# A change to a kernel

A Trainium2 kernel in Tile. Each change is traced through the code before it is run; then its result is given, and at the end why.

## The inputs

From the reference program:

~~~python
kernel_name = 'mk_perceiver_d2_seqx_r4_6a7776'
~~~

The reference program's inputs, by name, type and shape:

~~~text
x: float32 [16, 64, 256]
ctx_1024: float32 [16, 1024, 256]
L0_xattn_Wq: float32 [256, 16, 64]
L0_xattn_bq: float32 [16, 64]
L0_xattn_Wk: float32 [256, 16, 64]
L0_xattn_bk: float32 [16, 64]
L0_xattn_Wv: float32 [256, 16, 64]
L0_xattn_bv: float32 [16, 64]
L0_xattn_Wo: float32 [16, 64, 256]
L0_xattn_bo: float32 [256]
L0_attn_wq: float32 [256, 64]
L0_attn_bq: float32 [64]
L0_attn_wqc: float32 [64, 128]
L0_attn_bqc: float32 [128]
L0_attn_wqr: float32 [256, 128]
L0_attn_bqr: float32 [128]
L0_attn_wkv: float32 [256, 64]
L0_attn_bkv: float32 [64]
L0_attn_wkr: float32 [256, 128]
L0_attn_bkr: float32 [128]
L0_attn_wkc: float32 [64, 128]
L0_attn_bkc: float32 [128]
L0_attn_wv: float32 [64, 256]
L0_attn_bv: float32 [256]
L0_attn_wo: float32 [256, 256]
L0_attn_bo: float32 [256]
L0_ffn_theta: float32 [256, 256]
L0_ffn_phi: float32 [256, 256]
L0_ffn_theta_noise: float32 [256, 256]
L0_ffn_phi_noise: float32 [256, 256]
L1_xattn_gamma_x: float32 [256]
L1_xattn_beta_x: float32 [256]
L1_xattn_gamma_l: float32 [256]
L1_xattn_beta_l: float32 [256]
L1_xattn_Wq: float32 [256, 512]
L1_xattn_Wkv: float32 [256, 1024]
L1_xattn_Wo: float32 [512, 256]
L1_attn_Wq: float32 [256, 1024]
L1_attn_Wk: float32 [256, 1024]
L1_attn_Wv: float32 [256, 1024]
L1_attn_Wpost: float32 [1024, 256]
L1_ffn_Wr: float32 [256, 8]
L1_ffn_W1: float32 [8, 256, 1024]
L1_ffn_W2: float32 [8, 1024, 256]
~~~

## The kernel

This version passes the check below. Parts that the changes do not touch are left out, as marked.

~~~python
from contextlib import ExitStack
import concourse.bass as bass
import concourse.tile as tile
from concourse import mybir
from concourse.masks import make_identity
from concourse._compat import with_exitstack
F32 = mybir.dt.float32
AF = mybir.ActivationFunctionType
ALU = mybir.AluOpType
AX = mybir.AxisListType
P = 128
B, M, D = 16, 64, 256
NTOK = B * M
NT = NTOK // P
NC = D // P
N = 1024
NKT = N // P
EPS = 1e-5
MASKED = -3.0e38
TWO_PI = 6.283185307179586
ROUND = 12582912.0
# ... lines 22 to 28 stand in the diff
NROWB = 2048
A_WQ, A_WKV, A_WQR, A_WQRS, A_WKR, A_WKRS = 0, 64, 128, 256, 384, 512
K2_COS, K2_SIN, K2_CAUSAL, K2_HEAD, K2_HALF = 0, 64, 128, 192, 200
NK2 = 456
K6_TRI, K6_IOTA, K6_COL, K6_DESC, K6_SEL = 0, 128, 256, 257, 265
NK6 = 1289
@with_exitstack
def kernel_body(
    ctx: ExitStack,
# ... lines 38 to 65 left out
):
    nc = tc.nc
    glob = ctx.enter_context(tc.tile_pool(name="glob", bufs=1))
    small = ctx.enter_context(tc.tile_pool(name="small", bufs=4))
    ps = ctx.enter_context(tc.tile_pool(name="ps", bufs=3, space=bass.MemoryType.PSUM))
    xs = glob.tile([P, NT, D], F32, tag="xs", name="xs")
    ident = glob.tile([P, P], F32, tag="ident", name="ident")
    cols = glob.tile([P, NCOL], F32, tag="cols", name="cols")
    eps = glob.tile([P, 1], F32, tag="eps", name="eps")
    cstat = glob.tile([P, B * NKT, 2], F32, tag="cstat", name="cstat")
    cshift, crstd = cstat[:, :, 0], cstat[:, :, 1]
    def bank(shape, name):
        return ps.tile(shape, F32, tag="p", name=name)
    def copy(n, dst, src):
        if n % 2:
            nc.scalar.copy(dst, src)
        else:
            nc.vector.tensor_copy(dst, src)
    def load_weight(pool, w, name):
        t = pool.tile([P, w.shape[0] // P, w.shape[1]], F32, tag="w", name=name)
        nc.gpsimd.dma_start(out=t, in_=w.rearrange("(c p) n -> p c n", p=P))
        return t
# ... lines 88 to 99 stand in the diff
            nc.vector.tensor_scalar(
                dst[:, t, :], src[:, t, :], mv[:, t, 0:1], rstd[:, t : t + 1],
                ALU.subtract, ALU.mult,
            )
    def turn_tile(pool, xn, key, gain=None, shift=None):
        hT = pool.tile([P, NC, P], F32, tag="hT", name=f"hT_{key}")
        pt = bank([P, NC, P], f"lnT_{key}")
        for c in range(NC):
            nc.tensor.transpose(pt[:, c, :], xn[:, 0, c * P : (c + 1) * P], ident)
        if gain is None:
            nc.vector.tensor_copy(hT, pt)
        else:
            for c in range(NC):
                nc.scalar.activation(
                    hT[:, c, :], pt[:, c, :], AF.Identity,
                    bias=cols[:, shift + c : shift + c + 1],
                    scale=cols[:, gain + c : gain + c + 1],
                )
        return hT
    def project_tile(dst, w, w0, m, hT):
        for c in range(NC):
            nc.tensor.matmul(
                dst, lhsT=w[:, c, w0 : w0 + m], rhs=hT[:, c, :],
                start=(c == 0), stop=(c == NC - 1),
            )
    def soft_exp(pool, s, n, key):
        nmax = small.tile([P, 1], F32, tag="nmax", name=f"nmax_{key}")
        nc.vector.tensor_reduce(nmax, s, AX.X, ALU.max, negate=True)
        pr = pool.tile([P, n], F32, tag="pr", name=f"pr_{key}")
        total = small.tile([P, 1], F32, tag="total", name=f"total_{key}")
        nc.scalar.activation(pr, s, AF.Exp, bias=nmax, scale=1.0, accum_out=total)
        return pr, total
    def soft_norm(pr, total, key):
        inv = small.tile([P, 1], F32, tag="inv", name=f"inv_{key}")
        nc.vector.reciprocal(inv, total)
        nc.vector.tensor_scalar(pr, pr, inv, None, ALU.mult)
    wpool = ctx.enter_context(tc.tile_pool(name="wbig", bufs=4))
    stc = ExitStack()
    cpool = stc.enter_context(tc.tile_pool(name="ctx", bufs=6))
    stx = ExitStack()
# ... lines 140 to 147 stand in the diff
        nc.sync.dma_start(
            out=t,
            in_=context[b, h * 512 : (h + 1) * 512, :].rearrange("(t p) d -> p t d", p=P),
        )
# ... lines 152 to 157 stand in the diff
    make_identity(nc, ident)
# ... lines 159 to 166 stand in the diff
    aw2 = side.tile([64, 512], F32, tag="aw2", name="aw2")
    awo = side.tile([P, NC, D], F32, tag="awo", name="awo")
    wcs = side.tile([P, NC, 2, D], F32, tag="wcs", name="f_wcs")
    wqb = side.tile([P, NC, 16], F32, tag="wqb", name="x_wqb")
    bqk = side.tile([P, 16], F32, tag="bqk", name="x_bqk")
# ... lines 172 to 224 stand in the diff
    head = k2[:, K2_HEAD : K2_HEAD + 8].unsqueeze(2).broadcast_to([P, 8, 64])
    def small_stages(t):
        v = {}
        def norm(key):
            v["xn"] = a_one.tile([P, 1, D], F32, tag="xn", name=f"xn_{key}_{t}")
            layer_norm(a_one, xs[:, t : t + 1, :], v["xn"], f"{key}_{t}", 1)
        def turn(key):
            v["hT"] = turn_tile(a_one, v["xn"], f"{key}_{t}")
        def project():
            hT = v["hT"]
# ... lines 235 to 248 left out
            qT = a_one.tile([P, 2, P], F32, tag="qT", name=f"a_qT_{t}")
            kT = a_one.tile([P, 2, P], F32, tag="kT", name=f"a_kT_{t}")
# ... lines 251 to 287 left out
            v["oT"] = a_one.tile([P, 2, P], F32, tag="oT", name=f"a_oT_{t}")
# ... lines 289 to 300 left out
            pr = a_two.tile([P, 8, 64], F32, tag="pr", name=f"a_pr_{t}_{g}")
            nc.vector.scalar_tensor_tensor(pr, sc, 0.25, causal, ALU.mult, ALU.add)
            mx = small.tile([P, 8], F32, tag="mx", name=f"a_mx_{t}_{g}")
# ... lines 304 to 308 left out
            sm = small.tile([P, 8], F32, tag="sm", name=f"a_sm_{t}_{g}")
# ... lines 310 to 313 left out
        def self_turn(g):
            pr = v.pop(("pr", g))
            pt = bank([P, 4, P], f"a_pt_{t}_{g}")
            for j in range(4):
                nc.tensor.transpose(
                    pt[:, j, :], pr[:, 2 * j : 2 * j + 2, :].rearrange("p h k -> p (h k)"), ident
                )
            v["pT", g] = a_one.tile([P, 4, P], F32, tag="pT", name=f"a_pT_{t}_{g}")
            nc.scalar.copy(v["pT", g], pt)
        def self_attend(g):
            pT = v.pop(("pT", g))
            po = bank([P, P], f"a_po_{t}_{g}")
            for u in range(2):
                for j in range(4):
                    f0 = g * P + 32 * j
                    nc.tensor.matmul(
                        po[32 * j : 32 * j + 32, 64 * u : 64 * u + 64],
                        lhsT=v["vm"][:, u, f0 : f0 + 32], rhs=pT[:, j, 64 * u : 64 * u + 64],
                        start=True, stop=True,
                    )
            nc.scalar.copy(v["oT"][:, g, :], po)
# ... lines 335 to 370 left out
    st = ExitStack()
    two = st.enter_context(tc.tile_pool(name="x_two", bufs=2))
    one = st.enter_context(tc.tile_pool(name="x_one", bufs=1))
    ps_s = st.enter_context(tc.tile_pool(name="x_ps_s", bufs=2, space=bass.MemoryType.PSUM))
    ps_o = st.enter_context(tc.tile_pool(name="x_ps_o", bufs=1, space=bass.MemoryType.PSUM))
    NPAIR = 8
    NSTEP = B * NPAIR
    PER_TILE = 2 * NPAIR
    ctxT, qT, qk, kb, pT, acc, pct, oT, probs = {}, {}, {}, {}, {}, {}, {}, {}, {}
    def queries(t, g):
        if g == 0:
            qT[t] = one.tile([P, NPAIR, P], F32, tag="qT", name=f"x_qT_{t}")
        pq = bank([P, 4, P], f"x_pq_{t}_{g}")
        for j in range(4):
            i = 4 * g + j
            for c in range(NC):
                nc.tensor.matmul(
                    pq[:, j, :], lhsT=wq1[:, c, i * P : (i + 1) * P],
                    rhs=hT_x[t][:, c, :],
                    start=(c == 0), stop=(c == NC - 1),
                )
        for j in range(4):
            i = 4 * g + j
            nc.vector.tensor_scalar(
                qT[t][:, i, :], pq[:, j, :], cols[:, C_XBQ + i : C_XBQ + i + 1], 0.125,
                ALU.add, ALU.mult,
            )
    def key_bias(t):
        kb[t] = two.tile([P, 2, NPAIR], F32, tag="kb", name=f"x_kb_{t}")
        pb = bank([P, NPAIR, 2], f"x_pb_{t}")
        for c in range(NC):
            nc.tensor.matmul(
                pb, lhsT=hT_x[t][:, c, :], rhs=wqb[:, c, :],
                start=(c == 0), stop=(c == NC - 1),
            )
        b3 = bqk.rearrange("p (i h) -> p i h", h=2)
        for u in range(2):
            for h in range(2):
                at = slice(64 * u, 64 * u + 64)
                nc.vector.tensor_tensor(
                    kb[t][64 * h : 64 * h + 64, u, :], pb[at, :, h], b3[at, :, h], ALU.add
                )
    def absorb(t, g):
        if g == 0:
            qk[t] = two.tile([P, NC, 2, 16, M], F32, tag="qk", name=f"x_qk_{t}")
        pa = [bank([P, 2, NC, P], f"x_pa_{t}_{g}_{h}") for h in range(2)]
        for j in range(2):
            i = 2 * g + j
            for c in range(NC):
                for h in range(2):
                    r = slice(64 * h, 64 * h + 64)
                    nc.tensor.matmul(
                        pa[h][:, j, c, :], lhsT=wkT1[r, i, c * P : (c + 1) * P],
                        rhs=qT[t][r, i, :], start=True, stop=True,
                    )
        for h in range(2):
            for j in range(2):
                i = 2 * g + j
                copy(
                    h, qk[t][:, :, :, 2 * i + h, :],
                    pa[h][:, j].rearrange("p c (u q) -> p c u q", q=M),
                )
    def turn_context(b, g):
        if g == 0:
            ctxT[b] = two.tile([P, NC, N], F32, tag="ctxT", name=f"ctxT_{b}")
        h, c = g // 2, g % 2
        src = ctx_tiles[b][h]
        pt = bank([P, 4, P], f"ctxT_{b}_{g}")
# ... lines 439 to 448 stand in the diff
        sc = ps_s.tile([P, N], F32, tag="s", name=f"x_s_{s}")
        for n in range(2):
            for c in range(NC):
                nc.tensor.matmul(
                    sc[:, n * 512 : (n + 1) * 512],
# ... lines 454 to 457 left out
        nmax = small.tile([P, 1], F32, tag="nmax", name=f"nmax_x_{s}")
        nc.vector.tensor_reduce(nmax, sc, AX.X, ALU.max, negate=True)
        add = kb[t][:, u, i : i + 1]
        shift = small.tile([P, 1], F32, tag="shift", name=f"shift_x_{s}")
        nc.vector.scalar_tensor_tensor(shift, nmax, add, add, ALU.subtract, ALU.add)
        pr = two.tile([P, N], F32, tag="pr", name=f"pr_x_{s}")
        total = small.tile([P, 1], F32, tag="total", name=f"total_x_{s}")
        nc.scalar.activation(pr, sc, AF.Exp, bias=shift, scale=1.0, accum_out=total)
        probs[s] = pr, total
    def turn_probs(s):
        pr, total = probs.pop(s)
# ... lines 469 to 471 left out
            pT[w] = two.tile([P, NKT, 2, P], F32, tag="pT", name=f"x_pT_{w}")
# ... lines 473 to 482 left out
            pct[t] = one.tile([P, NC, 16, P], F32, tag="pct", name=f"x_pct_{t}")
# ... lines 484 to 495 left out
    def values(t, g):
        if g == 0:
            oT[t] = one.tile([P, NPAIR, P], F32, tag="oT", name=f"x_oT_{t}")
        pv = bank([P, 4, P], f"x_pv_{t}_{g}")
# ... lines 500 to 510 left out
        nc.vector.tensor_tensor(
            oT[t][:, 4 * g : 4 * g + 4, :], pv, bv.unsqueeze(2).broadcast_to([P, 4, P]), ALU.add
        )
    def output(t):
        po = bank([P, D], f"x_out_{t}")
        for i in range(NPAIR):
            nc.tensor.matmul(
                po, lhsT=oT[t][:, i, :], rhs=wo1[:, i, :],
                start=(i == 0), stop=(i == NPAIR - 1),
            )
        nc.vector.tensor_tensor(xs[:, t, :], po, xs[:, t, :], ALU.add)
# ... lines 522 to 536 stand in the diff
        if i == 2 and b + 2 < B:
            ctx_tiles[b + 2] = load_ctx(b + 2)
        if s == NSTEP - PER_TILE + 2:
            wkv4 = load_weight(wpool, l_wkv, "wkv4")
            wqo4 = wpool.tile([P, NC, 1024], F32, tag="w", name="wqo4")
# ... lines 542 to 549 left out
            raw = {hh: load_half(cpool, hh // 2, hh % 2, "l_ctx") for hh in range(2)}
        if s == NSTEP - 6:
            raw[2] = load_half(cpool, 1, 0, "l_ctx")
            inverse_std(crstd, crstd)
            nc.vector.scalar_tensor_tensor(
                cshift, cshift, -1.0, crstd, ALU.mult, ALU.mult
            )
        if s + 1 < NSTEP:
            scores(s + 1)
        turn_probs(s)
        if s >= 2:
# ... lines 561 to 572 stand in the diff
                norm_x(t + 1)
                hT_x[t + 1] = turn_tile(x_h, xn_x.pop(t + 1), f"x_{t + 1}")
            elif at in (7, 8):
                queries(t + 1, at - 7)
            elif at == 9:
                key_bias(t + 1)
            elif 10 <= at < 14:
                absorb(t + 1, at - 10)
    assert not pieces
# ... lines 582 to 586 left out
    pieces = small_stages(NT - 1)
    st.close()
    stx.close()
    with ExitStack() as st:
        one = st.enter_context(tc.tile_pool(name="l_one", bufs=1))
        two = st.enter_context(tc.tile_pool(name="l_two", bufs=2))
        prp = st.enter_context(tc.tile_pool(name="l_pr", bufs=3))
        kp = st.enter_context(tc.tile_pool(name="l_k", bufs=10))
        ps_s = st.enter_context(tc.tile_pool(name="l_ps_s", bufs=2, space=bass.MemoryType.PSUM))
        ps_o = st.enter_context(tc.tile_pool(name="l_ps_o", bufs=1, space=bass.MemoryType.PSUM))
        NPAIR = 4
        NSTEP = B * NPAIR
        NHALF = 2 * B
        PER_TILE = 2 * NPAIR
        k4 = wpool.tile([P, 2, N], F32, tag="w", name="k4")
        nc.sync.dma_start(out=k4, in_=k4_in.rearrange("p (u n) -> p u n", u=2))
        spare = wpool.tile([P, 2, 4, D], F32, tag="w", name="l_ctx_spare")
        wq4 = wqo4[:, 0, :].rearrange("p (c n) -> p c n", c=NC)
        wo4 = wqo4[:, 1, :].rearrange("p (c n) -> p c n", n=D)
        eps2 = one.tile([P, 1], F32, tag="eps2", name="l_eps2")
        nc.gpsimd.memset(eps2, EPS * EPS)
        blx = one.tile([P, NC], F32, tag="blx", name="l_blx")
# ... lines 609 to 615 stand in the diff
                b, h = divmod(hh, 2)
                raw[hh] = load_half(cpool, b, h, "l_ctx", spare[:, hh // 4 % 2] if hh % 4 == 3 else None)
        def normalise(qq):
# ... lines 619 to 621 left out
            for k in (2 * g, 2 * g + 1):
                at = 4 * hh + k
# ... lines 624 to 632 left out
                cnT[hh] = two.tile([P, NC, 512], F32, tag="cnT", name=f"l_cnT_{hh}")
# ... lines 634 to 663 left out
                kr2 = kT[b, i, n] = kp.tile([P, 512], F32, tag="kT", name=f"l_kT_{b}_{i}_{n}")
# ... lines 665 to 692 left out
            xn[t] = two.tile([P, D], F32, tag="xn", name=f"l_xn_{t}")
# ... lines 694 to 700 left out
            hT[t] = one.tile([P, 2, NC, P], F32, tag="hT", name=f"hT_l_{t}")
# ... lines 702 to 710 left out
        def queries(t):
            qT[t] = two.tile([P, NPAIR, P], F32, tag="qT", name=f"l_qT_{t}")
            for w, key in ((wq4, "pq"), (wkv4, "pkl")):
                pq = bank([P, NPAIR, P], f"l_{key}_{t}")
                for i in range(NPAIR):
                    for c in range(NC):
                        nc.tensor.matmul(
                            pq[:, i, :], lhsT=w[:, c, i * P : (i + 1) * P], rhs=hT[t][:, 0, c, :],
                            start=(c == 0), stop=(c == NC - 1),
                        )
                if key == "pq":
                    nc.scalar.mul(qT[t], pq, 0.125)
                else:
                    for h in range(2):
                        r = slice(64 * h, 64 * h + 64)
                        copy(h, klat[r, :, h, :], pq[r])
        def latent_values(t):
            vlat[t] = two.tile([P, 512], F32, tag="vlat", name=f"l_vlat_{t}")
            pv = bank([P, 512], f"l_pvl_{t}")
            for c in range(NC):
                nc.tensor.matmul(
                    pv, lhsT=hT[t][:, 1, c, :], rhs=wkv4[:, c, 512:1024],
# ... lines 733 to 735 left out
        plat = [
            one.tile([P, 2 * NPAIR, P], F32, tag=f"plat{k}", name=f"l_plat_{k}") for k in range(2)
# ... lines 738 to 740 left out
        def scores(w):
            b, g = divmod(w, 2)
            t, u = divmod(b, 2)
            at = slice(u * M, (u + 1) * M)
# ... lines 745 to 763 stand in the diff
            total = small.tile([P, 2], F32, tag="total2", name=f"total_l_{w}")
            totall = small.tile([P, 2], F32, tag="totall", name=f"totall_l_{w}")
            prl = two.tile([P, 2, M], F32, tag="prl", name=f"prl_l_{w}")
            pr = []
            for h in range(2):
                one_h = slice(h, h + 1)
                nc.vector.tensor_reduce(nmax[:, one_h], sc[h], AX.X, ALU.max, negate=True)
                nc.vector.tensor_tensor(nmax[:, one_h], nmax[:, one_h], nmaxl[:, one_h], ALU.min)
                pr.append(prp.tile([P, N], F32, tag="pr", name=f"pr_l_{w}_{h}"))
# ... lines 773 to 780 left out
        def turn_probs(s):
# ... lines 782 to 788 left out
                pT[w] = two.tile([P, NKT, 2, P], F32, tag="pT", name=f"l_pT_{w}")
# ... lines 790 to 796 left out
            if h == 1:
# ... lines 798 to 800 left out
                pt = bank([P, 2, M], f"l_ptl_{w}")
                nc.tensor.transpose(
                    pt.rearrange("p j q -> p (j q)"), prl.rearrange("p h k -> p (h k)"), ident
                )
                for e in range(2):
                    copy(
                        e,
                        plat[t % 2][64 * u : 64 * u + 64, :, u * M : (u + 1) * M].rearrange(
                            "p (i h) q -> p i h q", h=2
                        )[:, 2 * g : 2 * g + 2, e, :],
# ... lines 811 to 835 stand in the diff
            for i in range(NPAIR):
                for c in range(NC + 1):
                    for h in range(2):
                        e0 = i * P + 64 * h
                        slot = 4 * (i // 2) + 2 * h + i % 2
                        nc.tensor.matmul(
                            pv[64 * h : 64 * h + 64, i, :],
                            lhsT=wkv4[:, c, 512 + e0 : 576 + e0] if c < NC
                            else vlat[t][:, e0 : e0 + 64],
# ... lines 845 to 883 left out
        for s in range(NSTEP):
# ... lines 885 to 900 left out
            if t + 1 < NT:
# ... lines 902 to 907 left out
                elif at == 5:
                    queries(t + 1)
                elif at == 6:
                    latent_values(t + 1)
        assert not pieces
        for c in range(NC):
            gather(NSTEP // 2 - 1, c)
        values(NT - 1)
        output(NT - 1)
# ... lines 917 to 1071 stand in the diff
        hot = one.tile([P, NT, NE], F32, tag="hot", name="m_hot")
        nc.vector.tensor_reduce(red, pl, AX.X, ALU.max)
        nc.vector.tensor_tensor(prob, pl, each(red), ALU.subtract)
        nc.scalar.activation(prob, prob, AF.Exp)
        nc.vector.tensor_reduce(red, prob, AX.X, ALU.add)
        nc.vector.reciprocal(red, red)
        nc.vector.tensor_tensor(prob, prob, each(red), ALU.mult)
        nc.vector.tensor_reduce(top, prob, AX.X, ALU.max)
# ... lines 1080 to 1085 left out
        pr = bank([P, NT, NE], "m_rank")
        nc.tensor.matmul(pr, lhsT=k6[:, K6_TRI : K6_TRI + P], rhs=flat, start=True, stop=True)
        pn = bank([P, NT, NE], "m_count")
        nc.tensor.matmul(pn, lhsT=ones, rhs=flat, start=True, stop=True)
        before = one.tile([P, NT, NE], F32, tag="before", name="m_before")
# ... lines 1091 to 1167 left out
def _constants(np):
# ... lines 1169 to 1176 left out
    k2 = np.zeros((P, NK2), f)
# ... lines 1178 to 1186 left out
    k6 = np.zeros((P, NK6), f)
# ... lines 1188 to 1191 left out
    for e in range(8):
        k6[e, K6_SEL + e * P : K6_SEL + (e + 1) * P] = 1.0
    return k2, np.ascontiguousarray(k4), k6
def _layout(np, a):
    def columns(v, n):
        v = np.reshape(v, (-1,))
        return v.reshape(n, -1).T
    def tall(v):
        c = np.zeros((P, 1), np.float32)
        c[: v.size, 0] = v
# ... lines 1202 to 1207 stand in the diff
            columns(a["L0_xattn_bv"], 8),
            tall(a["L0_attn_bq"]),
            tall(a["L0_attn_bkv"]),
# ... lines 1211 to 1214 left out
            tall(a["L0_attn_bkr"]),
            tall(swapped(a["L0_attn_bkr"])),
            columns(a["L1_xattn_gamma_l"], 2),
# ... lines 1218 to 1223 stand in the diff
    rows = np.concatenate(
        [
            a["L0_xattn_bo"],
# ... lines 1227 to 1230 left out
    rowsb = np.concatenate(
        [np.reshape(a["L0_xattn_bk"], (-1,)), np.reshape(a["L0_xattn_bq"], (-1,))]
    )[None, :]
    k2, k4, k6 = _constants(np)
# ... lines 1235 to 1300 left out
~~~

## The check

Each version is built for the chip and then run in the instruction-level simulator with its race detector on. The run must end, and the outputs must be finite and agree with the reference within bounds. A version can fail by a data race, a semaphore race, a deadlock, NaN or inf, wrong values, a read of memory that it has not written, or a refusal by the build. The simulator fills memory that was never written with NaN and refuses most reads of bytes that still belong to an earlier tile. Tile gives a tile its slot at its first write; tiles of one tag take their slots in the order in which the code first writes them, while other ready work may be reordered; a deadlock over slots is found when the kernel is built.

## Change 1, to the kernel above

~~~diff
--- before.py
+++ after.py
@@ -22,7 +22,8 @@
 C_XBQ, C_XBV = 0, 8
 C_BQ, C_BKV, C_BQC, C_BKC, C_BQR, C_BQRS, C_BKR, C_BKRS = range(16, 24)
 C_GL, C_BL, C_GX, C_BX = 24, 26, 28, 30
-NCOL = 32
+C_XBK = 32
+NCOL = 48
 R_XBO, R_BV, R_BO = 0, 256, 512
 NROW = 768
 R_XBK, R_XBQ = 0, 1024
@@ -88,12 +89,12 @@
     def inverse_std(dst, var):
         nc.scalar.activation(dst, var, AF.Sqrt, bias=eps, scale=1.0)
         nc.vector.reciprocal(dst, dst)
-    def layer_norm(pool, src, dst, key, n=NT):
+    def layer_norm(pool, src, dst, key, n=NT, at=lambda ins: ins):
         st = pool.tile([P, n, 6], F32, tag="ln_st", name=f"st_{key}")
         mv = pool.tile([P, n, 2], F32, tag="ln_mv", name=f"mv_{key}")
         rstd = pool.tile([P, n], F32, tag="ln_rstd", name=f"rstd_{key}")
         for t in range(n):
-            nc.vector.bn_stats(st[:, t, :], src[:, t, :])
+            at(nc.vector.bn_stats(st[:, t, :], src[:, t, :]))
             nc.vector.bn_aggr(mv[:, t, :], st[:, t, :])
         inverse_std(rstd, mv[:, :, 1])
         for t in range(n):
@@ -140,8 +141,8 @@
     x_h = stx.enter_context(tc.tile_pool(name="x_h", bufs=2))
     early = ExitStack()
     side = early.enter_context(tc.tile_pool(name="side", bufs=1, side="right"))
-    a_one = early.enter_context(tc.tile_pool(name="a_one", bufs=1, side="right"))
-    a_two = early.enter_context(tc.tile_pool(name="a_two", bufs=2, side="right"))
+    prep = ExitStack()
+    sp = prep.enter_context(tc.tile_pool(name="prep", bufs=1, side="right"))
     def load_half(pool, b, h, name, t=None):
         if t is None:
             t = pool.tile([P, 4, D], F32, tag="ctx", name=f"{name}_{b}_{h}")
@@ -152,6 +153,8 @@
         return t
     def load_ctx(b):
         return [load_half(cpool, b, h, "ctx") for h in range(2)]
+    def pin(ins):
+        return tc.keep_in_program_order(ins)
     x3 = x.rearrange("(t p) d -> p t d", p=P)
     nc.sync.dma_start(out=xs[:, 0, :], in_=x3[:, 0, :])
     nc.sync.dma_start(out=cols, in_=cols_in)
@@ -159,8 +162,12 @@
     nc.gpsimd.memset(eps, EPS)
     wq1 = load_weight(wpool, x_wq, "wq1")
     ctx_tiles = {0: load_ctx(0)}
-    wkT1 = load_weight(wpool, x_wk, "wkT1")
+    wkT1 = wpool.tile([P, 8, D], F32, tag="w", name="wkT1")
+    wk3 = x_wk.rearrange("(c p) n -> p c n", p=P)
+    nc.gpsimd.dma_start(out=wkT1[:, 0:4, :], in_=wk3[:, 0:4, :])
+    nc.sync.dma_start(out=wkT1[:, 4:8, :], in_=wk3[:, 4:8, :])
     nc.sync.dma_start(out=xs[:, 1:, :], in_=x3[:, 1:, :])
+    ctx_tiles[1] = load_ctx(1)
     rows = side.tile([P, NROW], F32, tag="rows", name="rows")
     k2 = side.tile([P, NK2], F32, tag="k2", name="k2")
     aw1 = side.tile([P, NC, 640], F32, tag="aw1", name="aw1")
@@ -172,53 +179,50 @@
     xn_x, hT_x = {}, {}
     def norm_x(t):
         xn_x[t] = x_h.tile([P, 1, D], F32, tag="xn_x", name=f"xn_x_{t}")
-        layer_norm(x_h, xs[:, t : t + 1, :], xn_x[t], f"x_{t}", 1)
-    norm_x(0)
-    hT_x[0] = turn_tile(x_h, xn_x.pop(0), "x_0")
-    with tc.tile_pool(name="x_start", bufs=1) as sp:
-        rowsb = sp.tile([P, NROWB], F32, tag="rowsb", name="rowsb")
-        nc.gpsimd.dma_start(out=rowsb, in_=rowsb_in.broadcast_to([P, NROWB]))
-        wv1 = load_weight(wpool, x_wv, "wv1")
-        ctx_tiles[1] = load_ctx(1)
-        wo1 = load_weight(wpool, x_wo, "wo1")
-        nc.gpsimd.dma_start(out=rows, in_=rows_in.broadcast_to([P, NROW]))
-        nc.gpsimd.dma_start(out=k2, in_=k2_in)
-        nc.gpsimd.dma_start(out=aw1, in_=a_w1.rearrange("(c p) n -> p c n", p=P))
-        nc.gpsimd.dma_start(out=aw2, in_=a_w2)
-        nc.gpsimd.dma_start(out=awo, in_=a_wo.rearrange("(c p) n -> p c n", p=P))
-        fw = sp.tile([P, NC, 4, D], F32, tag="fw", name="fw")
-        nc.gpsimd.dma_start(out=fw, in_=f_w.rearrange("(c p) (k n) -> p c k n", p=P, k=4))
-        prod = sp.tile([P, NC, 1024], F32, tag="prod", name="x_prod")
-        bk_row = rowsb[:, R_XBK : R_XBK + 1024]
-        nc.gpsimd.tensor_tensor(
-            prod, wq1, bk_row.unsqueeze(1).broadcast_to([P, NC, 1024]), ALU.mult
+        layer_norm(x_h, xs[:, t : t + 1, :], xn_x[t], f"x_{t}", 1, pin)
+    rowsb = sp.tile([P, NROWB], F32, tag="rowsb", name="rowsb")
+    nc.gpsimd.dma_start(out=rowsb, in_=rowsb_in.broadcast_to([P, NROWB]))
+    fw = sp.tile([P, NC, 4, D], F32, tag="fw", name="fw")
+    nc.gpsimd.dma_start(out=fw, in_=f_w.rearrange("(c p) (k n) -> p c k n", p=P, k=4))
+    wv1 = load_weight(wpool, x_wv, "wv1")
+    wo1 = load_weight(wpool, x_wo, "wo1")
+    nc.gpsimd.dma_start(out=rows, in_=rows_in.broadcast_to([P, NROW]))
+    nc.gpsimd.dma_start(out=k2, in_=k2_in)
+    nc.gpsimd.dma_start(out=aw1, in_=a_w1.rearrange("(c p) n -> p c n", p=P))
+    nc.gpsimd.dma_start(out=aw2, in_=a_w2)
+    nc.gpsimd.dma_start(out=awo, in_=a_wo.rearrange("(c p) n -> p c n", p=P))
+    def prepare():
+        def bias_weights(k):
+            prod = sp.tile([P, 1024], F32, tag="prod", name=f"x_prod_{k}")
+            bk_row = rowsb[:, R_XBK : R_XBK + 1024]
+            other = wq1[:, k, :] if k < NC else rowsb[:, R_XBQ : R_XBQ + 1024]
+            dst = wqb[:, k, :] if k < NC else bqk
+            pin(nc.gpsimd.tensor_tensor(prod, other, bk_row, ALU.mult))
+            pin(nc.vector.tensor_reduce(dst, prod.rearrange("p (h e) -> p h e", e=64), AX.X, ALU.add))
+            nc.vector.tensor_scalar(dst, dst, 0.125, None, ALU.mult)
+        def forward_weights(c):
+            turns = sp.tile([P, 2, D], F32, tag="turns", name=f"f_turns_{c}")
+            for k in range(2):
+                pin(nc.gpsimd.tensor_tensor(
+                    wcs[:, c, k, :], fw[:, c, 2 * k, :], fw[:, c, 2 * k + 1, :], ALU.add
+                ))
+                nc.gpsimd.tensor_scalar(
+                    turns[:, k, :], wcs[:, c, k, :], 1.0 / TWO_PI, 0.25 if k == 0 else 0.0,
+                    ALU.mult, ALU.add,
+                )
+            nc.gpsimd.tensor_scalar(turns, turns, ROUND, ROUND, ALU.add, ALU.subtract)
+            both = wcs[:, c].rearrange("p k n -> p (k n)")
+            for part in (6.28125, 1.9350051879882812e-03, 3.0199160617950838e-07):
+                pin(nc.vector.scalar_tensor_tensor(
+                    both, turns.rearrange("p k n -> p (k n)"), -part, both, ALU.mult, ALU.add
+                ))
+            nc.gpsimd.tensor_scalar(wcs[:, c, 0, :], wcs[:, c, 0, :], 1.5707963267948966, None, ALU.add)
+            nc.gpsimd.tensor_scalar(wcs[:, c], wcs[:, c], 3.1415925, -3.1415925, ALU.min, ALU.max)
+        return (
+            [lambda k=k: bias_weights(k) for k in range(3)]
+            + [lambda c=c: forward_weights(c) for c in range(NC)]
+            + [lambda: pin(nc.scalar.activation(wcs, wcs, AF.Sin))]
         )
-        nc.vector.tensor_reduce(wqb, prod.rearrange("p c (h e) -> p c h e", e=64), AX.X, ALU.add)
-        prod2 = sp.tile([P, 1024], F32, tag="prod2", name="x_prod2")
-        nc.gpsimd.tensor_tensor(prod2, rowsb[:, R_XBQ : R_XBQ + 1024], bk_row, ALU.mult)
-        nc.vector.tensor_reduce(bqk, prod2.rearrange("p (h e) -> p h e", e=64), AX.X, ALU.add)
-        nc.vector.tensor_scalar(wqb, wqb, 0.125, None, ALU.mult)
-        nc.vector.tensor_scalar(bqk, bqk, 0.125, None, ALU.mult)
-        turns = sp.tile([P, NC, 2, D], F32, tag="turns", name="f_turns")
-        for k in range(2):
-            nc.gpsimd.tensor_tensor(
-                wcs[:, :, k, :], fw[:, :, 2 * k, :], fw[:, :, 2 * k + 1, :], ALU.add
-            )
-            nc.gpsimd.tensor_scalar(
-                turns[:, :, k, :], wcs[:, :, k, :], 1.0 / TWO_PI, 0.25 if k == 0 else 0.0,
-                ALU.mult, ALU.add,
-            )
-        nc.gpsimd.tensor_scalar(turns, turns, ROUND, ROUND, ALU.add, ALU.subtract)
-        for part in (6.28125, 1.9350051879882812e-03, 3.0199160617950838e-07):
-            nc.vector.scalar_tensor_tensor(
-                wcs.rearrange("p c k n -> p (c k n)"), turns.rearrange("p c k n -> p (c k n)"),
-                -part, wcs.rearrange("p c k n -> p (c k n)"), ALU.mult, ALU.add,
-            )
-        nc.gpsimd.tensor_scalar(
-            wcs[:, :, 0, :], wcs[:, :, 0, :], 1.5707963267948966, None, ALU.add
-        )
-        nc.gpsimd.tensor_scalar(wcs, wcs, 3.1415925, -3.1415925, ALU.min, ALU.max)
-        nc.scalar.activation(wcs, wcs, AF.Sin)
     cos = k2[:, K2_COS : K2_COS + 64].unsqueeze(1).broadcast_to([P, 2, 64])
     sin = k2[:, K2_SIN : K2_SIN + 64].unsqueeze(1).broadcast_to([P, 2, 64])
     causal = k2[:, K2_CAUSAL : K2_CAUSAL + 64].unsqueeze(1).broadcast_to([P, 8, 64])
@@ -439,10 +443,10 @@
         for k in range(4):
             nc.tensor.transpose(pt[:, k, :], src[:, k, c * P : (c + 1) * P], ident)
         copy(g, ctxT[b][:, c, h * 512 : (h + 1) * 512], pt.rearrange("p k t -> p (k t)"))
-        for k in (2 * c, 2 * c + 1):
-            stt = small.tile([P, 6], F32, tag="cst", name=f"cst_{b}_{h}_{k}")
-            nc.vector.bn_stats(stt, src[:, k, :])
-            nc.vector.bn_aggr(cstat[:, b * NKT + 4 * h + k, :], stt)
+    def context_stats(b, k):
+        stt = small.tile([P, 6], F32, tag="cst", name=f"cst_{b}_{k}")
+        pin(nc.vector.bn_stats(stt, ctx_tiles[b][k // 4][:, k % 4, :]))
+        nc.vector.bn_aggr(cstat[:, b * NKT + k, :], stt)
     def scores(s):
         b, i = divmod(s, NPAIR)
         t, u = divmod(b, 2)
@@ -522,15 +526,33 @@
         nc.gpsimd.tensor_tensor(
             xs[:, t, :], xs[:, t, :], rows[:, R_XBO : R_XBO + D], ALU.add
         )
-    for g in range(2):
-        queries(0, g)
+    def first_bias(g):
+        if g == 0:
+            kb[0] = two.tile([P, 2, NPAIR], F32, tag="kb", name="x_kb_0")
+        i0 = 4 * g
+        pb = bank([P, 4, 2], f"x_pb_0_{g}")
+        for j in range(4):
+            at = C_XBK + 2 * (i0 + j)
+            nc.tensor.matmul(
+                pb[:, j, :], lhsT=qT[0][:, i0 + j, :], rhs=cols[:, at : at + 2],
+                start=True, stop=True,
+            )
+        for u in range(2):
+            for h in range(2):
+                nc.vector.tensor_copy(
+                    kb[0][64 * h : 64 * h + 64, u, i0 : i0 + 4], pb[64 * u : 64 * u + 64, :, h]
+                )
+    norm_x(0)
+    hT_x[0] = turn_tile(x_h, xn_x.pop(0), "x_0")
+    queries(0, 0)
     for g in range(4):
         turn_context(0, g)
-    for g in range(4):
-        absorb(0, g)
-    key_bias(0)
+    absorb(0, 0)
+    absorb(0, 1)
+    first_bias(0)
     scores(0)
-    pieces = []
+    queries(0, 1)
+    pieces = prepare()
     for s in range(NSTEP):
         b, i = divmod(s, NPAIR)
         t, at = divmod(s, PER_TILE)
@@ -561,12 +583,22 @@
             gather((s - 2) // 2, s % 2)
         if b + 1 < B and i % 2 == 0:
             turn_context(b + 1, i // 2)
+        context_stats(b, i)
+        if s < 2:
+            absorb(0, 2 + s)
+        if s == 1:
+            first_bias(1)
         if t and at in (2, 3):
             values(t - 1, at - 2)
         if t and at == 4:
             output(t - 1)
+            assert not pieces
+            if t == 1:
+                prep.close()
+                a_one = early.enter_context(tc.tile_pool(name="a_one", bufs=1, side="right"))
+                a_two = early.enter_context(tc.tile_pool(name="a_two", bufs=2, side="right"))
             pieces = small_stages(t - 1)
-        elif pieces:
+        elif pieces and s > 1:
             pieces.pop(0)()
         if t + 1 < NT:
             if at == 5:
@@ -609,7 +641,7 @@
         nc.vector.tensor_tensor(
             blx, cols[:, C_BL : C_BL + NC], cols[:, C_BX : C_BX + NC], ALU.subtract
         )
-        cnT, kT, qT, vlat, pT, acc, pct, oT, probs = ({} for _ in range(9))
+        cnT, kT, qT, vlat, pT, pct, oT, probs = ({} for _ in range(8))
         xn, hT = {}, {}
         def fetch(hh):
             if hh not in raw and hh < NHALF:
@@ -745,19 +777,19 @@
             sc = [ps_s.tile([P, N], F32, tag="s", name=f"l_s_{w}_{h}") for h in range(2)]
             sl = bank([P, 2, M], f"l_sl_{w}")
             for j in range(2):
-                nc.tensor.matmul(
+                pin(nc.tensor.matmul(
                     sl[64 * j : 64 * j + 64], lhsT=qT[t][:, 2 * g + j, at],
                     rhs=klat[:, 2 * g + j, :, at], start=True, stop=True,
-                )
+                ))
             for n in range(2):
                 for j in range(2):
                     k = kT.pop((b, 2 * g + j, n))
                     for h in range(2):
                         r = slice(64 * h, 64 * h + 64)
-                        nc.tensor.matmul(
+                        pin(nc.tensor.matmul(
                             sc[h][64 * j : 64 * j + 64, n * 512 : (n + 1) * 512],
                             lhsT=qT[t][r, 2 * g + j, at], rhs=k[r, :], start=True, stop=True,
-                        )
+                        ))
             nmax = small.tile([P, 2], F32, tag="nmax2", name=f"nmax_l_{w}")
             nmaxl = small.tile([P, 2], F32, tag="nmaxl", name=f"nmaxl_l_{w}")
             nc.vector.tensor_reduce(nmaxl, sl, AX.X, ALU.max, negate=True)
@@ -811,25 +843,25 @@
                         pt[64 * e : 64 * e + 64],
                     )
                 del probs[w]
+        sums = ps_o.tile([P, NC, 4, M], F32, tag="o", name="l_po")
         def gather(w, c):
             b, g = divmod(w, 2)
             t, u = divmod(b, 2)
             if w % 4 == 0 and c == 0:
                 pct[t] = one.tile([P, NC, 8, P], F32, tag="pct", name=f"l_pct_{t}")
-            if c == 0:
-                acc[w] = ps_o.tile([P, NC, 4, M], F32, tag="o", name=f"l_po_{w}")
+            acc = sums[:, c]
             f = slice(c * P, (c + 1) * P)
             for k in range(NKT):
                 nc.tensor.matmul(
-                    acc[w][:, c], lhsT=raw[2 * b + k // 4][:, k % 4, f], rhs=pT[w][:, k],
+                    acc, lhsT=raw[2 * b + k // 4][:, k % 4, f], rhs=pT[w][:, k],
                     start=(k == 0), stop=(k == NKT - 1),
                 )
             nc.scalar.activation(
-                pct[t][:, c, 4 * g : 4 * g + 4, u * M : (u + 1) * M], acc[w][:, c], AF.Identity,
+                pct[t][:, c, 4 * g : 4 * g + 4, u * M : (u + 1) * M], acc, AF.Identity,
                 scale=cols[:, C_GX + c : C_GX + c + 1],
             )
             if c == NC - 1:
-                del pT[w], acc[w]
+                del pT[w]
         def values(t):
             oT[t] = one.tile([P, NPAIR, P], F32, tag="oT", name=f"l_oT_{t}")
             pv = bank([P, NPAIR, P], f"l_pv_{t}")
@@ -917,155 +949,162 @@
     early.close()
     stc.close()
     stw = ctx.enter_context(ExitStack())
-    wq5 = load_weight(wpool, s_wq, "wq5")
-    wk5 = load_weight(wpool, s_wk, "wk5")
-    wv5 = load_weight(wpool, s_wv, "wv5")
-    wo5 = load_weight(wpool, s_wo, "wo5")
-    hT = stw.enter_context(tc.tile_pool(name="hT", bufs=1)).tile([P, NC, NTOK], F32, tag="hT", name="hT")
-    def transpose_tokens(src, key):
-        for n in range(2):
-            for c in range(NC):
-                pt = bank([P, 4, P], f"lnT_{key}_{n}_{c}")
-                for k in range(4):
-                    nc.tensor.transpose(
-                        pt[:, k, :], src[:, 4 * n + k, c * P : (c + 1) * P], ident
-                    )
-                copy(c, hT[:, c, n * 512 : (n + 1) * 512], pt.rearrange("p k t -> p (k t)"))
-    def project(dst, w, w0, m, rhs_n):
-        for c in range(NC):
-            nc.tensor.matmul(
-                dst, lhsT=w[:, c, w0 : w0 + m], rhs=hT[:, c, rhs_n * 512 : (rhs_n + 1) * 512],
-                start=(c == 0), stop=(c == NC - 1),
-            )
-    with ExitStack() as st:
-        one = st.enter_context(tc.tile_pool(name="s_one", bufs=1))
-        two = st.enter_context(tc.tile_pool(name="s_two", bufs=2))
-        ps_s = st.enter_context(tc.tile_pool(name="s_ps_s", bufs=1, space=bass.MemoryType.PSUM))
-        NPAIR = 8
-        xn = one.tile([P, NT, D], F32, tag="xn", name="xn5")
-        layer_norm(one, xs, xn, "s")
-        transpose_tokens(xn, "s")
-        qbd = one.tile([P, NPAIR, 8, P], F32, tag="qbd", name="s_qbd")
-        nc.gpsimd.memset(qbd, 0.0)
-        oT = one.tile([P, NPAIR, NTOK], F32, tag="oT", name="s_oT")
-        scored = {}
-        def projections(n):
-            kT = one.tile([P, NPAIR, 512], F32, tag="kT", name=f"s_kT_{n}")
-            v = one.tile([P, 4, 1024], F32, tag="v", name=f"s_v_{n}")
-            for i in range(NPAIR):
-                pq = bank([P, 512], f"s_pq_{n}_{i}")
-                project(pq, wq5, i * P, P, n)
-                for h in range(2):
-                    r = slice(64 * h, 64 * h + 64)
-                    copy(h, qbd[r, i, :, r], pq[r].rearrange("p (b q) -> p b q", q=M))
-                pk = bank([P, 512], f"s_pk_{n}_{i}")
-                project(pk, wk5, i * P, P, n)
-                nc.vector.tensor_scalar(kT[:, i, :], pk, 0.125, None, ALU.mult)
-            for k in range(4):
-                t = 4 * n + k
-                for j in range(2):
-                    pv = bank([P, 512], f"s_pv_{n}_{k}_{j}")
-                    for c in range(NC):
-                        nc.tensor.matmul(
-                            pv, lhsT=hT[:, c, t * P : (t + 1) * P],
-                            rhs=wv5[:, c, j * 512 : (j + 1) * 512],
-                            start=(c == 0), stop=(c == NC - 1),
-                        )
-                    nc.scalar.copy(v[:, k, j * 512 : (j + 1) * 512], pv)
-            return kT, v
-        def self_scores(t, kT):
-            k = t % 4
-            sc = ps_s.tile([P, 1536], F32, tag="s", name=f"s_s_{t}")
-            s3 = sc[:, :1024].rearrange("p (a k) -> p a k", k=M)
-            for i in range(NPAIR):
-                for u in range(2):
-                    nc.tensor.matmul(
-                        s3[:, 2 * i + u, :], lhsT=qbd[:, i, 2 * k + u, :],
-                        rhs=kT[:, i, k * P + u * M : k * P + (u + 1) * M], start=True, stop=True,
-                    )
-            mx = small.tile([P, 16], F32, tag="mx16", name=f"s_mx_{t}")
-            nc.vector.tensor_reduce(mx, s3, AX.X, ALU.max)
-            pr = two.tile([P, 16, M], F32, tag="pr", name=f"s_pr_{t}")
-            nc.vector.tensor_tensor(
-                pr, s3, mx.unsqueeze(2).broadcast_to([P, 16, M]), ALU.subtract
-            )
-            nc.scalar.activation(pr, pr, AF.Exp)
-            scored[t] = pr
-        def self_attend(t, v):
-            k = t % 4
-            pr = scored.pop(t)
-            sm = small.tile([P, 16], F32, tag="sm16", name=f"s_sm_{t}")
-            nc.vector.tensor_reduce(sm, pr, AX.X, ALU.add)
-            nc.vector.reciprocal(sm, sm)
-            nc.vector.tensor_tensor(pr, pr, sm.unsqueeze(2).broadcast_to([P, 16, M]), ALU.mult)
-            for g in range(2):
-                pt = bank([P, 4, P], f"s_pt_{t}_{g}")
-                for j in range(4):
-                    i = 4 * g + j
-                    nc.tensor.transpose(
-                        pt[:, j, :], pr[:, 2 * i : 2 * i + 2, :].rearrange("p u k -> p (u k)"), ident
-                    )
-                pT = two.tile([P, 4, P], F32, tag="pT", name=f"s_pT_{t}_{g}")
-                copy(g, pT, pt)
-                for u in range(2):
-                    r = slice(64 * u, 64 * u + 64)
-                    po = bank([P, 4, P], f"s_po_{t}_{g}_{u}")
-                    for j in range(4):
-                        i = 4 * g + j
-                        nc.tensor.matmul(
-                            po[:, j, :], lhsT=v[r, k, i * P : (i + 1) * P], rhs=pT[r, j, :],
-                            start=True, stop=True,
-                        )
-                    q0 = t * P + u * M
-                    for h in range(2):
-                        e = slice(64 * h, 64 * h + 64)
-                        copy(h, oT[e, 4 * g : 4 * g + 4, q0 : q0 + M], po[e, :, e])
-        for n in range(2):
-            kT, v = projections(n)
-            self_scores(4 * n, kT)
-            for t in range(4 * n, 4 * n + 4):
-                if t + 1 < 4 * n + 4:
-                    self_scores(t + 1, kT)
-                self_attend(t, v)
-        for i in range(NPAIR):
-            nc.scalar.activation(oT[:, i, :], oT[:, i, :], AF.Gelu)
-        for t in range(NT):
-            po = bank([P, D], f"s_out_{t}")
-            for i in range(NPAIR):
-                nc.tensor.matmul(
-                    po, lhsT=oT[:, i, t * P : (t + 1) * P], rhs=wo5[:, i, :],
-                    start=(i == 0), stop=(i == NPAIR - 1),
-                )
-            nc.vector.tensor_tensor(xn[:, t, :], po, xn[:, t, :], ALU.add)
-            nc.gpsimd.tensor_tensor(xs[:, t, :], xs[:, t, :], xn[:, t, :], ALU.add)
     NE, FF = m_w1.shape[0], m_w1.shape[2]
     NF = FF // P
     CAP = NTOK // NE
     assert CAP == P
+    late = stw.enter_context(tc.tile_pool(name="m_early", bufs=1))
+    xn_m = late.tile([P, NT, D], F32, tag="xn", name="xn6")
+    logits = late.tile([P, NT, NE], F32, tag="logits", name="m_logits")
+    k6 = late.tile([P, NK6], F32, tag="k6", name="k6")
+    wr = late.tile([P, NC, NE], F32, tag="wr", name="wr")
+    with ExitStack() as st:
+        wq5 = load_weight(wpool, s_wq, "wq5")
+        wk5 = load_weight(wpool, s_wk, "wk5")
+        wv5 = load_weight(wpool, s_wv, "wv5")
+        wo5 = load_weight(wpool, s_wo, "wo5")
+        nc.sync.dma_start(out=k6, in_=k6_in)
+        nc.sync.dma_start(out=wr, in_=m_wr.rearrange("(c p) n -> p c n", p=P))
+        two = st.enter_context(tc.tile_pool(name="s_two", bufs=2))
+        ps_s = st.enter_context(tc.tile_pool(name="s_ps_s", bufs=2, space=bass.MemoryType.PSUM))
+        ps_o = st.enter_context(tc.tile_pool(name="s_ps_o", bufs=2, space=bass.MemoryType.PSUM))
+        NPAIR = 8
+        xn, hT, qT, kT, vs, sc, prs, pTs, oT = ({} for _ in range(9))
+        def norm(t):
+            xn[t] = two.tile([P, 1, D], F32, tag="xn", name=f"s_xn_{t}")
+            layer_norm(two, xs[:, t : t + 1, :], xn[t], f"s_{t}", 1)
+        def turn(t):
+            hT[t] = turn_tile(two, xn[t], f"s_{t}")
+        def heads(t, w, dst, g, key, scale):
+            if g == 0:
+                dst[t] = two.tile([P, NPAIR, P], F32, tag=key, name=f"s_{key}_{t}")
+            pq = bank([P, 4, P], f"s_p{key}_{t}_{g}")
+            for j in range(4):
+                project_tile(pq[:, j, :], w, (4 * g + j) * P, P, hT[t])
+            if scale is None:
+                nc.vector.tensor_copy(dst[t][:, 4 * g : 4 * g + 4, :], pq)
+            else:
+                nc.scalar.mul(dst[t][:, 4 * g : 4 * g + 4, :], pq, scale)
+        def self_values(t, j):
+            if j == 0:
+                vs[t] = two.tile([P, 1024], F32, tag="v", name=f"s_v_{t}")
+            pv = bank([P, 512], f"s_pv_{t}_{j}")
+            for c in range(NC):
+                nc.tensor.matmul(
+                    pv, lhsT=hT[t][:, c, :], rhs=wv5[:, c, j * 512 : (j + 1) * 512],
+                    start=(c == 0), stop=(c == NC - 1),
+                )
+            copy(j, vs[t][:, j * 512 : (j + 1) * 512], pv)
+        def self_scores(t):
+            s2 = [ps_s.tile([P, 4, 2, M], F32, tag="s", name=f"s_s_{t}_{h}") for h in range(2)]
+            for g in range(4):
+                for u in range(2):
+                    at = slice(u * M, (u + 1) * M)
+                    for j in range(2):
+                        for h in range(2):
+                            r = slice(64 * h, 64 * h + 64)
+                            nc.tensor.matmul(
+                                s2[h][64 * j : 64 * j + 64, g, u, :],
+                                lhsT=qT[t][r, 2 * g + j, at], rhs=kT[t][r, 2 * g + j, at],
+                                start=True, stop=True,
+                            )
+            prs[t] = []
+            for h in range(2):
+                s3 = s2[h].rearrange("p g u k -> p (g u) k")
+                mx = small.tile([P, 8], F32, tag="mx", name=f"s_mx_{t}_{h}")
+                nc.vector.tensor_reduce(mx, s3, AX.X, ALU.max)
+                pr = two.tile([P, 8, M], F32, tag=f"pr{h}", name=f"s_pr_{t}_{h}")
+                nc.vector.tensor_tensor(
+                    pr, s3, mx.unsqueeze(2).broadcast_to([P, 8, M]), ALU.subtract
+                )
+                nc.scalar.activation(pr, pr, AF.Exp)
+                sm = small.tile([P, 8], F32, tag="sm", name=f"s_sm_{t}_{h}")
+                nc.vector.tensor_reduce(sm, pr, AX.X, ALU.add)
+                nc.vector.reciprocal(sm, sm)
+                nc.gpsimd.tensor_tensor(
+                    pr, pr, sm.unsqueeze(2).broadcast_to([P, 8, M]), ALU.mult
+                )
+                prs[t].append(pr)
+        def self_turn(t, h):
+            pt = bank([P, 4, P], f"s_pt_{t}_{h}")
+            for g in range(4):
+                nc.tensor.transpose(
+                    pt[:, g, :], prs[t][h][:, 2 * g : 2 * g + 2, :].rearrange("p u k -> p (u k)"), ident
+                )
+            pTs[t, h] = two.tile([P, 4, P], F32, tag=f"pT{h}", name=f"s_pT_{t}_{h}")
+            copy(h, pTs[t, h], pt)
+        def self_attend(t):
+            po = [ps_o.tile([P, NPAIR, M], F32, tag="o", name=f"s_po_{t}_{u}") for u in range(2)]
+            for i in range(NPAIR):
+                for h in range(2):
+                    for u in range(2):
+                        r = slice(64 * u, 64 * u + 64)
+                        e0 = (2 * i + h) * M
+                        nc.tensor.matmul(
+                            po[u][64 * h : 64 * h + 64, i, :], lhsT=vs[t][r, e0 : e0 + M],
+                            rhs=pTs[t, h][r, i // 2, (i % 2) * M : (i % 2) * M + M],
+                            start=True, stop=True,
+                        )
+            oT[t] = two.tile([P, NPAIR, P], F32, tag="oT", name=f"s_oT_{t}")
+            for u in range(2):
+                nc.scalar.activation(oT[t][:, :, u * M : (u + 1) * M], po[u], AF.Gelu)
+        def self_output(t):
+            po = bank([P, D], f"s_out_{t}")
+            for i in range(NPAIR):
+                nc.tensor.matmul(
+                    po, lhsT=oT[t][:, i, :], rhs=wo5[:, i, :],
+                    start=(i == 0), stop=(i == NPAIR - 1),
+                )
+            nc.vector.tensor_tensor(xn[t][:, 0, :], po, xn[t][:, 0, :], ALU.add)
+            nc.gpsimd.tensor_tensor(xs[:, t, :], xs[:, t, :], xn[t][:, 0, :], ALU.add)
+            layer_norm(two, xs[:, t : t + 1, :], xn_m[:, t : t + 1, :], f"m_{t}", 1)
+        def route(t):
+            hm = turn_tile(two, xn_m[:, t : t + 1, :], f"m_{t}")
+            pl = bank([P, NE], f"m_logits_{t}")
+            for c in range(NC):
+                nc.tensor.matmul(
+                    pl, lhsT=hm[:, c, :], rhs=wr[:, c, :], start=(c == 0), stop=(c == NC - 1)
+                )
+            nc.vector.tensor_copy(logits[:, t, :], pl)
+        norm(0)
+        turn(0)
+        for t in range(NT + 2):
+            if t < NT:
+                heads(t, wq5, qT, 0, "q", 0.125)
+                heads(t, wk5, kT, 0, "k", None)
+            if 1 <= t <= NT:
+                self_turn(t - 1, 0)
+            if t < NT:
+                heads(t, wq5, qT, 1, "q", 0.125)
+                heads(t, wk5, kT, 1, "k", None)
+            if 1 <= t <= NT:
+                self_turn(t - 1, 1)
+            if t < NT:
+                self_values(t, 0)
+            if 1 <= t <= NT:
+                self_attend(t - 1)
+            if t < NT:
+                self_values(t, 1)
+                self_scores(t)
+            if t + 1 < NT:
+                norm(t + 1)
+            if 1 <= t <= NT:
+                self_output(t - 1)
+            if t + 1 < NT:
+                turn(t + 1)
+            if t >= 2:
+                route(t - 2)
     def load_expert(e):
         return load_weight(wpool, m_w1[e], f"w1_{e}"), load_weight(wpool, m_w2[e], f"w2_{e}")
     with ExitStack() as st:
         one = st.enter_context(tc.tile_pool(name="m_one", bufs=1))
         two = st.enter_context(tc.tile_pool(name="m_two", bufs=2))
-        k6 = one.tile([P, NK6], F32, tag="k6", name="k6")
-        nc.sync.dma_start(out=k6, in_=k6_in)
-        wr = one.tile([P, NC, NE], F32, tag="wr", name="wr")
-        nc.sync.dma_start(out=wr, in_=m_wr.rearrange("(c p) n -> p c n", p=P))
         experts = {e: load_expert(e) for e in range(2)}
         ones = one.tile([P, P], F32, tag="ones", name="ones")
         nc.gpsimd.memset(ones, 1.0)
-        xn = one.tile([P, NT, D], F32, tag="xn", name="xn6")
-        layer_norm(one, xs, xn, "m")
-        transpose_tokens(xn, "m")
+        xn, pl = xn_m, logits
         def each(ap):
             return ap.unsqueeze(2).broadcast_to([P, NT, NE])
-        pl = bank([P, NT, NE], "m_logits")
-        for t in range(NT):
-            for c in range(NC):
-                nc.tensor.matmul(
-                    pl[:, t, :], lhsT=hT[:, c, t * P : (t + 1) * P], rhs=wr[:, c, :],
-                    start=(c == 0), stop=(c == NC - 1),
-                )
         red = one.tile([P, NT], F32, tag="red", name="m_red")
         prob = one.tile([P, NT, NE], F32, tag="prob", name="m_prob")
         top = one.tile([P, NT], F32, tag="top", name="m_top")
@@ -1202,6 +1241,9 @@
         return c
     def swapped(w):
         return np.concatenate([w[..., P // 2 :], w[..., : P // 2]], axis=-1)
+    bk = np.zeros((P, 8, 2), np.float32)
+    for h in range(2):
+        bk[64 * h : 64 * h + 64, :, h] = a["L0_xattn_bk"].reshape(8, 2, 64)[:, h, :].T
     cols = np.concatenate(
         [
             columns(a["L0_xattn_bq"], 8),
@@ -1218,6 +1260,7 @@
             columns(a["L1_xattn_beta_l"], 2),
             columns(a["L1_xattn_gamma_x"], 2),
             columns(a["L1_xattn_beta_x"], 2),
+            bk.reshape(P, 16),
         ],
         axis=1,
     )
~~~

### Trace

1. The diff in order.
 - `NCOL` 32 to 48, `C_XBK = 32`; `_layout` appends `bk.reshape(P, 16)`.
 - `layer_norm` gains `at`; `pin` wraps `tc.keep_in_program_order`.
 - Pool `prep` (right side) replaces `x_start`; `a_one` and `a_two` open later, at t == 1.
 - `wkT1` is loaded by two DMAs; `ctx_tiles[1]` is loaded earlier.
 - `prepare()` yields six pieces that write `wqb`, `bqk`, `wcs`.
 - The statistics leave `turn_context` for `context_stats(b, k)`, which writes `cstat`.
 - `first_bias` writes `kb[0]`; queries, absorb and bias of tile 0 are spread out.
 - Second stage: `acc[w]` becomes one PSUM tile `sums`; score matmuls are pinned.
 - Self-attention is rewritten per token tile; the router moves into it, with pool `m_early`.

2. Columns. The old layout has 32 columns, and `bk` adds 8·2 = 16, giving 48. In `first_bias`, `at = C_XBK + 2 * (i0 + j)` picks columns 2i and 2i+1, and `bk[64h:64h+64, i, h]` is zero for the other head. `qT[0]` already holds (q + bq)·0.125, so the product is the key bias with its scale. The copy sends `pb[64u.., :, h]` to `kb[0][64h.., u, i0:i0+4]`, the same map as `key_bias`. This is correct.

3. Are the pieces of tile 0 ready in time? `scores(0)` needs pair 0, and `absorb(0, 0)` and `absorb(0, 1)` give pairs 0 to 3. `absorb(0, 2)` runs at s=0 and `absorb(0, 3)` at s=1. `scores(4)` is issued at s=3, after `first_bias(1)` at s=1. The order is correct.

4. `prepare`: `elif pieces and s > 1` pops at s=2..7, so all six are gone by s=20, where `t and at == 4` first holds. `key_bias(1)` at s=9 (t=0, at=9) reads `wqb` after the pops at s=2..4. `prep.close()` then precedes `a_one` on the same side. The later assert at s=36 has 15 steps behind it that can pop, while the last tile of the loop gets only 11 pops and the old final assert passes. It closes.

5. Space with `prep` open, in bytes per partition.
 - `glob`: 8192+512+192+32+1024 = 9952. `small`, 11 visible tags: 1408.
 - `wbig` 32768; `ctx` 24576; `x_h` 2·2144 = 4288.
 - `side`: 3072+1824+5120+2048+2048+4096+128+64 = 18400.
 - `x_two`: 128+32768+16384+8192+16384 = 73856. `x_one`: 24576.
 - `prep`: 8192+8192+4096+2048 = 22528.
 The total is 212352. The Trainium skill's SBUF page gives about 208 KiB usable, 212992 bytes. It fits by about 500 bytes on the visible tags. A hidden small tag costs 128 bytes, so a small risk of refusal remains.

6. Context slots. `ctx` has six buffers, two per batch. `load_ctx(b + 2)` at i == 2 reuses the slots of b-1. The last gather of b-1 is at s = 8b+1, and `context_stats(b - 1, 7)` is at s = 8b-1. Both stand before s = 8b+2. The raw tiles are safe.

7. Who consumes `cstat`, and when? The kept lines in the loop read:
 `if s == NSTEP - 6:` ... `inverse_std(crstd, crstd)` and then `scalar_tensor_tensor(cshift, cshift, -1.0, crstd, ...)`.
 Both cover all B·NKT = 128 columns. NSTEP = 16·8 = 128, so this is s = 122, with b = 15 and i = 2.
 - Before the change, `turn_context(15, g)` ran at b=14, i = 0, 2, 4, 6, that is at s = 112..118. All eight statistics of batch 15 stood before s=122.
 - After it, `context_stats(b, i)` writes column `b * NKT + k`. At s=0 it writes column 0; at s=64, column 64; at s=121, column 121. At s=122 it stands below the `NSTEP - 6` block. Columns 122 to 127 are therefore written at s = 122..127, after the block.

8. Does any earlier write cover columns 122..127? `cstat` is a `glob` tile in a single buffer, and the printed lines have no memset of it. The only printed writer ahead of that block is the `bn_aggr` in `context_stats`. Could the scheduler lift the later `bn_aggr` above the Sqrt? The Sqrt reads and writes those columns first in program order, so the dependency tracking keeps the later `bn_aggr` behind it. The pins change nothing about that. Thus the Sqrt over `crstd` takes six never-written columns, which the simulator holds as NaN. Sqrt, `reciprocal` and the multiply then write NaN into `crstd` and `cshift`. Afterwards `bn_aggr` replaces these with a raw mean and variance, so batch 15 would also be normalised wrongly in the second stage.

9. `sums`: NC·4·M·4 = 2048 bytes, one bank. For c=0 all eight matmuls finish before c=1 begins with `start`, so the bits cleared over the bank belong to a finished group. The ScalarE read shares the bank with the next matmuls; the per-tensor bank tracking serialises it, as the single buffer forces for the next w. This closes.

10. Self-attention PSUM: 3 + 2 + 2 = 7 banks. `s2[h]` receives only rows 64h, and `po[u]` only rows 64u, so different row tiles never share a bank, which the PSUM page of the Trainium skill warns of. Layout: `pr` has partitions 64j+q, the transpose gives `pT[64u+k, g, 64j+q]`, and the read `[r, i // 2, (i % 2) * M...]` matches i = 2g+j. The scale 0.125 moves from k to q, once.

11. Slots there: `norm(t + 1)` wants a third `xn` while `xn[t - 1]` is read by the later `self_output(t - 1)`. Its final write waits, but `self_output(t - 1)` depends on nothing from `xn[t + 1]`. The `ln_*` tags have two slots, one held by `norm`, one for the layer norm inside `self_output`. There is no cycle. `hT` at t=2: `turn(3)` takes the slot of `hT[1]`, and `route(0)` that of `hT[2]`, whose readers came earlier.

12. Router: `logits` is filled for t=0..7 by `route(t - 2)` with t up to 9. `xn_m` is filled by `self_output`. The uses of `xn` and `pl` are aliased. Part of the expert code is left out.

13. Weighing. The `cstat` fault occurs on every schedule, at s=122, long before any output comparison. It is a consumption of unwritten columns that the simulator sees as NaN passing through Sqrt and reciprocal. The expected first report is NaN on the way. The same event could be reported as an unwritten read, and without either report wrong values for batch 15 would follow. The narrow space total is a lesser risk.

Verdict before the run: it produces NaN or inf (chance of passing: 4 in 100).

### Result

The version read memory that it had not written, or went out of bounds.

~~~text
RuntimeError: Attempt to read data for sbuf tensor cstat_68 (id: 10) accessed memory that's partially uninitialized
~~~

## Trying a fix

Steps 7 and 8 found this fault. The message names `cstat_68` (id 10); "partially uninitialized" fits columns 122 to 127 at s = 122. Both statements must follow `context_stats(15, 7)`, so they move behind the loop, which keeps the new spread of the statistics.

~~~diff
--- before.py
+++ after.py
@@ -573,8 +573,4 @@
         if s == NSTEP - 6:
             raw[2] = load_half(cpool, 1, 0, "l_ctx")
-            inverse_std(crstd, crstd)
-            nc.vector.scalar_tensor_tensor(
-                cshift, cshift, -1.0, crstd, ALU.mult, ALU.mult
-            )
         if s + 1 < NSTEP:
             scores(s + 1)
@@ -611,4 +607,8 @@
             elif 10 <= at < 14:
                 absorb(t + 1, at - 10)
+    inverse_std(crstd, crstd)
+    nc.vector.scalar_tensor_tensor(
+        cshift, cshift, -1.0, crstd, ALU.mult, ALU.mult
+    )
     assert not pieces
     for c in range(NC):
~~~

After s = 127 all 128 column pairs hold a mean and a variance, and each is converted once. The second stage, whose pools open later, is likely the first reader. No tile or byte is added, and the build already passed. The remaining risk is a later fault in `sums` or the rewritten self-attention, which the first stop hid; steps 9 to 11 make that unlikely. Chance of passing: 84 in 100.

The patched version passed the check.

The patched version passed in the simulator, not on a chip. The patch cures the fault: all 128 column pairs are written before the Sqrt, and `context_stats` stays in its own steps. It gives up the chance to convert `crstd` and `cshift` from s = 122 on, beside the last steps. Converting columns 0 to 121 there and the rest behind the loop would be another place; no run tested that. That the second stage reads them first rests on left-out lines.

## Why change 1 failed

A reader of a whole table has to stand, in program order, after the writer of its last column: the tracked dependency keeps the order of the code and does not supply a write that comes later. This comes from the code's program order and the check's refusal of unwritten reads. The old kernel was protected because `turn_context` ran one batch ahead. By the code a chip would be harmed too: Sqrt would take leftover bytes, and the later `bn_aggr` would leave raw mean and variance in those columns for the second stage.

The trace in hindsight. The cause was right, but the forecast kind was not: NaN was expected where the simulator refused the read. Steps 7 and 8 decide the case, and their step and column numbers recount correctly.

Step 13 is false in "The expected first report is NaN on the way": the run was stopped at the read, not by a NaN in a result. Step 8 has the same slip in "Sqrt, `reciprocal` and the multiply then write NaN".

The space total of step 5 recounts to 212352 bytes; the build accepted the kernel, which settles that doubt. The patched version, by passing the check, bears out the conclusions of steps 9 to 11 in the simulator. Step 12 leaves part of the expert code unseen.

To carry over. When a change delays the producer of a table filled column by column, compare the step of its last write with the step and the place in the loop body of each unchanged reader that takes the whole table.
